# A change to a kernel

A Trainium2 kernel in raw Bass. Each change is traced through the code before it is run; then its result is given, and at the end why.

## The inputs

From the reference program:

~~~python
kernel_name = 'mk_adaln_d1_jaxref_r8_d071d9'
_drawn_inputs = setup_inputs
def setup_inputs(seed: int=0):
    np.random.seed(seed)
    _w = jnp.asarray
    def _L0_attn_setup():
        import jax, jax.numpy as jnp
        import numpy as np
        BLOCK_H = 32
        BLOCK_W = 32
        N_FEAT = 512
        K_FEAT = 512
        key = jax.random.key(seed)
        k1, k2, k3 = jax.random.split(key, 3)
        data = jax.random.normal(k1, (4, 128, K_FEAT), dtype=jnp.float32)
        weight = jax.random.normal(k2, (N_FEAT, K_FEAT), dtype=jnp.float32) * 0.02
        nb, kb = (N_FEAT // BLOCK_H, K_FEAT // BLOCK_W)
        block_pattern = jax.random.randint(k3, (nb, kb), 0, 2, dtype=jnp.int32)
        mask = jnp.repeat(jnp.repeat(block_pattern, BLOCK_H, axis=0), BLOCK_W, axis=1)
        return {'data': data, 'weight': weight, 'mask': mask}
    _L0_attn_in = _L0_attn_setup()
    def _L0_ffn_setup():
        import jax, jax.numpy as jnp
        import numpy as np
        HIDDEN = 512
        INTER = 1376
        SPARSITY = 0.5
        def _ternary_weight(key, out_dim, in_dim, sparsity):
            k_mask, k_sign = jax.random.split(key)
            nonzero = jax.random.bernoulli(k_mask, 1.0 - sparsity, (out_dim, in_dim))
            sign = jnp.where(jax.random.bernoulli(k_sign, 0.5, (out_dim, in_dim)), 1.0, -1.0)
            return (nonzero * sign).astype(jnp.float32)
        key = jax.random.key(seed)
        kx, kg, ku, kd, ksg, ksu, ksd = jax.random.split(key, 7)
        x = jax.random.normal(kx, (4, 256, HIDDEN), dtype=jnp.float32)
        Wg = _ternary_weight(kg, INTER, HIDDEN, SPARSITY)
        Wu = _ternary_weight(ku, INTER, HIDDEN, SPARSITY)
        Wd = _ternary_weight(kd, HIDDEN, INTER, SPARSITY)
        ag = jax.random.uniform(ksg, (INTER,), dtype=jnp.float32, minval=0.5, maxval=1.5) / np.sqrt(HIDDEN)
        au = jax.random.uniform(ksu, (INTER,), dtype=jnp.float32, minval=0.5, maxval=1.5) / np.sqrt(HIDDEN)
        ad = jax.random.uniform(ksd, (HIDDEN,), dtype=jnp.float32, minval=0.5, maxval=1.5) / np.sqrt(INTER)
        return {'x': x, 'Wg': Wg, 'Wu': Wu, 'Wd': Wd, 'ag': ag, 'au': au, 'ad': ad}
    _L0_ffn_in = _L0_ffn_setup()
    _L0_c = _w((lambda *s: np.random.randn(*s).astype(np.float32) * 0.05)(2, 512))
    _L0_wmod = _w((lambda *s: np.random.randn(*s).astype(np.float32) * 0.05)(512, 6 * 512) * 512 ** (-0.5))
    _d = {'L0_attn_data': _L0_attn_in['data'], 'L0_attn_weight': _L0_attn_in['weight'], 'L0_attn_mask': _L0_attn_in['mask'], 'L0_ffn_Wg': _L0_ffn_in['Wg'], 'L0_ffn_Wu': _L0_ffn_in['Wu'], 'L0_ffn_Wd': _L0_ffn_in['Wd'], 'L0_ffn_ag': _L0_ffn_in['ag'], 'L0_ffn_au': _L0_ffn_in['au'], 'L0_ffn_ad': _L0_ffn_in['ad'], 'L0_c': _L0_c, 'L0_wmod': _L0_wmod}
    _x0 = _d['L0_attn_data']
    _d['L0_attn_data'] = jax.random.normal(jax.random.fold_in(jax.random.key(seed), 1), (2, 512, 512), dtype=_x0.dtype)
    del _x0
    return _d
def setup_inputs(seed=0):
    import zlib
    import numpy as np
    out = dict(_drawn_inputs(seed))
    spreads = {}
    factors = {'L0_ffn_ag': 3.044, 'L0_ffn_au': 3.55, 'L0_ffn_ad': 3.581}
    for name, (base, spread) in spreads.items():
        noise = np.random.default_rng([zlib.crc32(name.encode()), seed]).standard_normal(out[name].shape)
        drawn = base * np.exp(spread * noise) if base else spread * noise
        out[name] = jnp.asarray(drawn.astype(out[name].dtype))
    for name, factor in factors.items():
        out[name] = (out[name] * factor).astype(out[name].dtype)
    return out
~~~

## The kernel

This version passes the check below. Parts that the changes do not touch are left out, as marked.

~~~python
from contextlib import ExitStack
import concourse.bass as bass
from concourse import mybir
F32 = mybir.dt.float32
F32R = mybir.dt.float32r
I32 = mybir.dt.int32
U16 = mybir.dt.uint16
U8 = mybir.dt.uint8
ALU = mybir.AluOpType
ACT = mybir.ActivationFunctionType
AX_X = mybir.AxisListType.X
AX_XY = mybir.AxisListType.XY
P = 128
D = 512
KT = D // P
NB = 2
TT = 4
SEQ = TT * P
F = 1376
C = -(-F // P)
FT = F - (C - 1) * P
BLK = 32
NBLK = D // BLK
EPS = 1e-5
GATE_MIN = 0.25
STEPS = NB * C
WARM_UP = 17
BY_POOL = TT
SETS = KT + 2
BLOCKS = [2, 2, 2, 2, KT, 3 * KT]
MOST = max(BLOCKS)
H1_CHUNK = C + -NB * KT * SEQ // (3 * D)
LAG = 2
HELD = 4
HALF = D // 2
SHIFT = BLK + NB
CHECKS_AT = {0: 1, 1: 1, 2: 1, 3: 2}
GROUPS = [(0, 5), (5, C)]
GROUP_OF = [g for g, (a, b) in enumerate(GROUPS) for _ in range(a, b)]
def gu_bank(s, u):
    return 3 if (s, u) == (1, 1) else (2 * s + u + 2) % 3
def adaln_block(nc, x, att_w, att_mask, cond, mod_ln1, mod_ln2, mod_gate, w_gu, w_gu_tail, w_down,
                scales, scales_tail, down_scale, out):
    with ExitStack() as ctx:
        def sb(name, shape, dt=F32):
            return ctx.enter_context(nc.sbuf_tensor(name, shape, dt))
        def sem(name):
            return ctx.enter_context(nc.semaphore(name))
        xt = sb("xt", [P, NB * TT, D])
        xn = sb("xn", [P, TT, D])
# ... lines 51 to 56 left out
        rows = sb("rows", [P, 3, P])
# ... lines 58 to 62 left out
        adc = sb("adc", [P, KT])
        gcol = sb("gcol", [P, 2, KT, NB])
        gscr = sb("gscr", [P, 2, KT, NB])
        grow = sb("grow", [KT * NB, P])
        gate_line = nc.dram_tensor("gate_line", (NB, KT, P), F32, kind="Internal").ap()
        condt = sb("condt", [P, KT, NB])
        sc = sb("sc", [P, KT, MOST * SHIFT])
        ident = sb("ident", [P, P])
        blkones = sb("blkones", [P, P])
        onerow = sb("onerow", [P, 1])
        onecol = sb("onecol", [P, 1])
        msum = sb("msum", [P, KT, NBLK])
        keep = sb("keep", [P, KT, NBLK])
        colv = sb("colv", [P, 2, KT, NB])
        modc = sb("modc", [P, 2, KT, 4])
        bns = sb("bns", [P, 2 * NB, TT, 6])
        mv = sb("mv", [P, 2 * NB, TT, 2])
        veps = sb("veps", [P, 2 * NB, TT])
        rstd = sb("rstd", [P, 2 * NB, TT])
        mhalf = sb("mhalf", [P, TT])
        chk = sb("chk", [P, C])
        flagv = sb("flagv", [P, len(GROUPS)])
        flags = sb("flags", [1, len(GROUPS)], I32)
        gates = maskt[:, :, :].bitcast(F32)
        xq = modw[:, 0, :, :].rearrange("p t (j k c) -> p t j k c", j=P // BLK, k=KT)
        xb = modw[:, 1, :, :].rearrange("p t (i k c) -> p t i k c", i=P // BLK, k=KT)
        h1 = wffn[:, H1_CHUNK:C, :].rearrange("p c n -> p (c n)")[:, 0:NB * KT * SEQ]\
            .rearrange("p (b k t) -> p b k t", b=NB, k=KT)
        silu_g = awork[:, 0:2, :]
        inner = awork[:, 2:4, :]
        def raw_gu(c, u, k):
            return wffn[:, c, (u * KT + k) * P:(u * KT + k + 1) * P]
        def raw_d(c):
            return wffn[:, c, 2 * D:3 * D]
        def whi_d(s):
            return ht[:, 0, 1, 0, :] if s == STEPS - 1 else whi_dn[:, s % 3, :]
        def inner_part(s, part):
            return ht[:, 0, 0, part, :] if s == STEPS - 1 else in_split[:, s % 3, part, :]
        bank = [ctx.enter_context(nc.psum_tensor(f"bank{i}", [P, D], F32)) for i in range(8)]
        d_cond = sem("d_cond")
        d_x = [sem(f"d_x{t}") for t in range(NB * TT)]
        d_ln1 = [sem(f"d_ln1_{k}") for k in range(KT)]
        d_att = [sem(f"d_att{k}") for k in range(KT)]
        d_mask = [sem(f"d_mask{k}") for k in range(KT)]
        d_ln2 = [sem(f"d_ln2_{k}") for k in range(2)]
        d_gate = [sem(f"d_gate{k}") for k in range(2)]
        d_ffn = [sem(f"d_ffn{c}") for c in range(C)]
        d_small = sem("d_small")
        d_out = sem("d_out")
        zeroed = sem("zeroed")
        tail_zero = sem("tail_zero")
        ident_z = sem("ident_z")
        ident_ok = sem("ident_ok")
        consts_ok = sem("consts_ok")
        silu_c = sem("silu_c")
        rows_done = sem("rows_done")
        rows_copied = sem("rows_copied")
        cols_done = sem("cols_done")
        cols_ok = sem("cols_ok")
        modc_ok = sem("modc_ok")
        gate_s = sem("gate_s")
        gate_a = sem("gate_a")
# ... lines 125 to 130 left out
        d_gates = sem("d_gates")
# ... lines 132 to 139 left out
        xn_ok = sem("xn_ok")
        xt_done = sem("xt_done")
# ... lines 142 to 146 left out
        x1_ok = sem("x1_ok")
# ... lines 148 to 155 left out
        up_mm = sem("up_mm")
        silu_ok = sem("silu_ok")
        inner_ok = sem("inner_ok")
        in_hi = sem("in_hi")
        in_lo = sem("in_lo")
        down_mm = sem("down_mm")
        acc_mm = sem("acc_mm")
        acc_read = sem("acc_read")
        out_ok = sem("out_ok")
        out_last = sem("out_last")
        half_mm = sem("half_mm")
        half_read = sem("half_read")
        def wait_down(eng, s):
            if s % C == C - 1:
                eng.wait_ge(acc_mm, TT * (s // C + 1))
            else:
                eng.wait_ge(down_mm, s - s // C + 1)
        block = ctx.enter_context(nc.Block())
        @block.sync
        def _(sp):
            for t in range(TT):
                sp.dma_start(xt[:, t, :], x[t * P:(t + 1) * P, :]).then_inc(d_x[t], 16)
            def load_att(k):
                sp.dma_start(maskt[:, k, :], att_mask[k * P:(k + 1) * P, :]).then_inc(d_mask[k], 16)
                sp.dma_start(modw[:, k // 2, 2 * (k % 2):2 * (k % 2) + 2, :], mod_ln1[k])\
                  .then_inc(d_ln1[k], 16)
                sp.dma_start(awork[:, k, :], att_w[k * P:(k + 1) * P, :]).then_inc(d_att[k], 16)
            def load_x(t):
                sp.dma_start(xt[:, t, :], x[t * P:(t + 1) * P, :]).then_inc(d_x[t], 16)
            for k in range(KT):
                load_att(k)
            for t in range(TT, NB * TT):
                load_x(t)
            sp.dma_start(modw[:, 2, :, :], mod_gate[0]).then_inc(d_gate[0], 16)
            sp.wait_ge(rows_done, 2)
            sp.dma_start(modw[:, 0, :, :], mod_ln2[0]).then_inc(d_ln2[0], 16)
            for c in range(C):
                if c == H1_CHUNK:
                    sp.wait_ge(att_done, NB * TT)
                if c == 1:
                    sp.wait_ge(rows_done, 4)
                    sp.dma_start(modw[:, 1, :, :], mod_ln2[1]).then_inc(d_ln2[1], 16)
                    sp.wait_ge(rows_done, KT + 1)
                    sp.dma_start(modw[:, 2, :, :], mod_gate[1]).then_inc(d_gate[1], 16)
                if c < C - 1:
                    sp.dma_start(wffn[:, c, 0:2 * D], w_gu[c]).then_inc(d_ffn[c], 16)
                    sp.dma_start(raw_d(c), w_down[c * P:(c + 1) * P, :]).then_inc(d_ffn[c], 16)
                else:
                    sp.wait_ge(tail_zero, 1)
                    sp.dma_start(wffn[:, c, 0:2 * D].rearrange("p (n i) -> p n i", i=P)[:, :, 0:FT],
                                 w_gu_tail).then_inc(d_ffn[c], 16)
                    sp.dma_start(wffn[0:FT, c, 2 * D:3 * D], w_down[c * P:F, :])\
                      .then_inc(d_ffn[c], 16)
            sp.wait_ge(xn_ok, 4 * TT)
            for j in range(P // BLK):
                for i in range(P // BLK):
                    sp.dma_start(modw[BLK * j:BLK * (j + 1), 1, :, i * P:(i + 1) * P],
                                 modw[BLK * i:BLK * (i + 1), 0, :, j * P:(j + 1) * P]).then_inc(d_blocks[j], 16)
            sp.wait_ge(grow_ok, 1)
            for b in range(NB):
                sp.dma_start(gate_line[b], grow[b * KT:(b + 1) * KT, :]).then_inc(d_line, 16)
            sp.wait_ge(d_line, 16 * NB)
            sp.wait_ge(msum_ok, KT)
            sp.dma_start(gates[:, NB:2 * NB, :].rearrange("p b n -> p (b n)"),
                         gate_line.rearrange("b k i -> (b k i)").partition_broadcast(P))\
              .then_inc(d_gates, 16)
            for n in range(BY_POOL):
                sp.wait_ge(out_ok, n + 1)
                sp.dma_start(out[n * P:(n + 1) * P, :], xt[:, n, :]).then_inc(d_out, 16)
            sp.wait_ge(d_out, 16 * (NB * TT + 1))
        @block.gpsimd
        def _(pool):
            pool.memset(ident[:, :], 0.0).then_inc(ident_z, 1)
            pool.memset(mhalf[:, :], -0.5).then_inc(ident_z, 1)
            pool.wait_ge(ident_z, 2)
            pool.affine_select(out=ident[:, :], in_=ident[:, :], compare_op=ALU.not_equal, fill=1.0,
                               base=0, pattern=[[-1, P]], channel_multiplier=1).then_inc(ident_ok, 1)
            def inverse_deviation(q, half):
                two = slice(2 * half, 2 * half + 2)
                pool.wait_ge(stats_ok, TT * q + 2 * half + 2)
                pool.tensor_scalar(veps[:, q, two], mv[:, q, two, 1], EPS, None, ALU.add)\
                    .then_inc(veps_ok, 1)
                pool.wait_ge(veps_ok, 2 * q + half + 1)
                pool.tensor_tensor(rstd[:, q, two], veps[:, q, two], mhalf[:, 0:2], ALU.pow)\
                    .then_inc(rstd_ok, 1)
            def mask_weights(k):
                if k == 0:
                    pool.wait_ge(xn_ok, TT)
                pool.wait_ge(d_att[k], 16)
                pool.wait_ge(keep_ok, k + 1)
                w = awork[:, k, :].rearrange("p (b i) -> p b i", i=BLK)
                pool.tensor_tensor(w, w, keep[:, k, :].unsqueeze(2).to_broadcast([P, NBLK, BLK]),
                                   ALU.mult).then_inc(masked, 1)
            def add_to_x(b, t):
                n = b * TT + t
                pool.wait_ge(att_read, n + 1)
                pool.tensor_tensor(xt[:, n, :], xt[:, n, :], xn[:, t, :], ALU.add).then_inc(x1_ok, 1)
            inverse_deviation(0, 0)
            inverse_deviation(0, 1)
            for k in range(KT):
                mask_weights(k)
            inverse_deviation(1, 0)
            inverse_deviation(1, 1)
            for b in range(NB):
                for t in range(TT):
                    add_to_x(b, t)
                inverse_deviation(2 + b, 0)
                inverse_deviation(2 + b, 1)
                if b == 0:
                    pool.wait_ge(att_done, NB * TT)
                    pool.memset(wffn[:, C - 1, :], 0.0).then_inc(tail_zero, 1)
            for n in range(BY_POOL):
                pool.wait_ge(acc_read, n + 1)
                pool.tensor_tensor(xt[:, n, :], xt[:, n, :], xn[:, n % TT, :], ALU.add)\
                    .then_inc(out_ok, 1)
        @block.scalar
        def _(act):
            act.dma_start(condt[:, :, :], cond).then_inc(d_cond, 16)
            act.dma_start(scal[:, 0:C - 1, :], scales).then_inc(d_small, 16)
            act.dma_start(adc[:, :], down_scale).then_inc(d_small, 16)
            act.wait_ge(zeroed, 2)
            act.dma_start(scal[0:FT, C - 1, :], scales_tail).then_inc(d_small, 16)
            act.wait_ge(d_cond, 16)
            act.wait_ge(zeroed, 3)
            act.activation(sc[:, :, :].rearrange("p j (i m) -> p j i m", m=SHIFT)[:, :, :, 0:NB],
                           condt[:, :, :].unsqueeze(2).to_broadcast([P, KT, MOST, NB]), ACT.Silu)\
               .then_inc(silu_c, 1)
            ROWS_BANK = [6, 6, 6, 6, 6, 2]
            ROWS_SLOT = [0, 1, 0, 1, 2, 0]
            ROWS_LAST = {2: 0, 3: 1, 5: 2}
            def copy_rows(n):
                act.wait_ge(rows_done, n + 1)
                if n in ROWS_LAST:
                    act.wait_ge(cols_done, ROWS_LAST[n] + 1)
                if n == KT:
                    act.activation(rows[:, ROWS_SLOT[n], :], bank[ROWS_BANK[n]][:, 0:P], ACT.Copy)\
                       .then_inc(rows_copied, 1)
                else:
                    if n == 0:
                        act.wait_ge(consts_ok, 6)
                    act.activation(rows[:, ROWS_SLOT[n], :], bank[ROWS_BANK[n]][:, 0:P], ACT.Identity,
                                   bias=onerow[:, 0:1]).then_inc(rows_copied, 1)
            def copy_gate(n, src):
                act.wait_ge(gate_done, n + 1)
                act.wait_ge(msum_ok, KT)
                act.activation(gates[:, n, :], src[:, :], ACT.Copy).then_inc(gate_ok, 1)
            def modulate(n):
                q, k = divmod(n, KT)
                layer, b = divmod(q, NB)
                act.wait_ge(xt_done, n + 1)
                act.wait_ge(modc_ok, k + 1 if layer == 0 else KT + 1)
                if q < 2:
                    dst = h1[:, b, k, :]
                else:
                    dst = hbuf[:, n % 2, :]
                    if n >= 10:
                        act.wait_ge(h_lo, n - 9)
                src = bank[4 + n % 2][:, :] if q < 2 else bank[n % 2][:, :] if q == 2 else xn[:, k, :]
                act.activation(dst, src, ACT.Identity,
                               bias=modc[:, layer, k, 2 + b:3 + b],
                               scale=modc[:, layer, k, b:b + 1]).then_inc(h_ok, 1)
            def check_chunk(c):
                act.wait_ge(d_ffn[c], 32)
                if c == C - 1:
                    act.wait_ge(tail_zero, 1)
                if c:
                    act.wait_ge(checked, c)
                low = wffn[:, c, :].bitcast(U16).rearrange("p (n h) -> p n h", h=2)[:, :, 0]
                act.activation(junk[:, :], low, ACT.Copy, accum_out=chk[:, c:c + 1])\
                   .then_inc(checked, 1)
            def round_gu(s):
                act.wait_ge(d_ffn[s % C], 32)
                if s >= 2:
                    act.wait_ge(up_mm, s - 1)
                act.activation(whi_gu[:, s % 2, :], wffn[:, s % C, 0:2 * D], ACT.Copy)\
                   .then_inc(wgu_hi, 1)
            def round_d(s):
                if s == STEPS - 1:
                    act.wait_ge(up_mm, C)
                elif s >= 3:
                    wait_down(act, s - 3)
                act.activation(whi_d(s), raw_d(s % C), ACT.Copy).then_inc(wd_hi, 1)
            for k in range(KT):
                copy_rows(k)
# ... lines 340 to 359 left out
            for s in range(STEPS):
# ... lines 361 to 372 left out
                round_d(s)
                if s > 0:
                    for _ in range(CHECKS_AT.get(s, 0)):
                        check_chunk(next(check_at))
                if s == 5:
                    act.wait_ge(gate_done, NB + 1)
                    act.activation(grow[:, :], bank[3][0:KT * NB, 0:P], ACT.Copy).then_inc(grow_ok, 1)
                if 6 <= s < 10:
                    modulate(6 + s)
            for n in range(BY_POOL, NB * TT - 1):
                act.wait_ge(out_last, n - BY_POOL + 1)
                act.dma_start(out[n * P:(n + 1) * P, :], xt[:, n, :]).then_inc(d_out, 16)
            n = NB * TT - 1
            for i in range(2):
                cols = slice(i * HALF, (i + 1) * HALF)
                act.wait_ge(out_last, n - BY_POOL + 1 + i)
                act.dma_start(out[n * P:(n + 1) * P, cols], xt[:, n, cols]).then_inc(d_out, 16)
        @block.vector
        def _(dve):
            dve.memset(blkones[:, :], 0.0).then_inc(zeroed, 1)
            dve.memset(scal[:, C - 1, :], 0.0).then_inc(zeroed, 1)
            dve.memset(sc[:, :, :], 0.0).then_inc(zeroed, 1)
            dve.wait_ge(zeroed, 3)
            for g in range(P // BLK):
                s = slice(g * BLK, (g + 1) * BLK)
                dve.memset(blkones[s, s], 1.0).then_inc(consts_ok, 1)
            dve.memset(onecol[:, :], 1.0).then_inc(consts_ok, 1)
            scale_rows = ident[:, 0:2 * KT * NB].rearrange("p (k v b) -> p v b k", v=2, b=NB)[:, 0, :, :]
            dve.wait_ge(ident_ok, 1)
            dve.tensor_reduce(onerow[:, :], scale_rows, AX_XY, ALU.add).then_inc(consts_ok, 1)
            def stats(q, t):
                n = q * TT + t
                if q < 2:
                    dve.wait_ge(d_x[n], 16)
                else:
                    dve.wait_ge(x1_ok, n - NB * TT + 1)
                dve.bn_stats(bns[:, q, t, :], xt[:, n % (NB * TT), :]).then_inc(bn_done, 1)
                dve.wait_ge(bn_done, n + 1)
                dve.bn_aggr(mv[:, q, t, :], bns[:, q, t, :]).then_inc(stats_ok, 1)
            def normalise(q, tiles=range(TT)):
                if q:
                    dve.wait_ge(xt_done, TT * q)
                if q >= 2:
                    dve.wait_ge(x1_ok, TT * (q - 1))
                if q == 3:
                    dve.wait_ge(rows_done, SETS)
                for t in tiles:
                    if t % 2 == 0:
                        dve.wait_ge(rstd_ok, 2 * q + t // 2 + 1)
                        dve.wait_ge(stats_ok, TT * q + t + 2)
                    dst, src = xn[:, t, :], xt[:, q % NB * TT + t, :]
                    if q == 3:
                        dst = xq[:, t, :, :, :].rearrange("p j k c -> p k j c")
                        src = src.rearrange("p (k j c) -> p k j c", k=KT, c=BLK)
                    dve.tensor_scalar(dst, src, mv[:, q, t, 0:1], rstd[:, q, t:t + 1],
                                      ALU.subtract, ALU.mult).then_inc(xn_ok, 1)
            def transpose_blocks(k):
                for j in range(P // BLK):
                    dve.wait_ge(d_blocks[j], 16 * (P // BLK))
                dve.wait_ge(xt_done, 3 * TT)
                dve.transpose(xn[:, k, :].rearrange("p (t i c) -> p t i c", t=TT, c=BLK), xb[:, :, :, k, :])\
                   .then_inc(xt_done, 1)
            def sum_mask(k):
                dve.wait_ge(d_mask[k], 16)
                dve.tensor_reduce(msum[:, k, :], maskt[:, k, :].rearrange("p (b i) -> p b i", i=BLK),
                                  AX_X, ALU.add).then_inc(msum_ok, 1)
            def keep_blocks(k):
                dve.wait_ge(blk_done, k + 1)
                dve.tensor_scalar(keep[:, k, :], bank[7][:, 0:NBLK], 0.0, None, ALU.is_gt)\
                   .then_inc(keep_ok, 1)
            def sum_columns(use, src, first, count, dst):
                dve.wait_ge(cols_done, use + 1)
                part = src[:, 0:P].rearrange("p (j r) -> p r j", r=BLK)[:, first * NB:(first + count) * NB, :]
                return dve.tensor_reduce(dst, part, AX_X, ALU.add)
            def mod_columns(n):
                if n < KT:
                    sum_columns(n, bank[7], 0, 2, modc[:, 0, n, :]).then_inc(modc_ok, 1)
                else:
                    sum_columns(KT + 1, bank[3], 0, 2 * KT, modc[:, 1, :, :].rearrange("p k v -> p (k v)"))\
                        .then_inc(modc_ok, 1)
            def gate_sums(layer):
                sum_columns(KT + layer, bank[3 if layer else 7], 2 * KT * layer, KT,
                            colv[:, layer, :, :].rearrange("p i b -> p (i b)")).then_inc(cols_ok, 1)
            def split(n):
                b, k = divmod(n - NB * KT, KT)
                i = n - NB * KT + 1
                dve.wait_ge(h_ok, n + 1)
                dve.tensor_copy(ht[:, b, k, 0, :], hbuf[:, n % 2, :]).then_inc(h_hi, 1)
                dve.wait_ge(h_hi, i)
                dve.tensor_tensor(ht[:, b, k, 1, :], hbuf[:, n % 2, :],
                                  ht[:, b, k, 0, :].bitcast(F32), ALU.subtract).then_inc(h_lo, 1)
            def guard_gate(layer):
                dve.wait_ge(cols_ok, layer + 1)
                g = colv[:, layer, :, :]
                half_sign, gate = gscr[:, layer, :, :], gcol[:, layer, :, :]
                dve.tensor_scalar(half_sign, g, 0.0, 0.5, ALU.is_ge, ALU.subtract)\
                   .then_inc(gate_s, 1)
                dve.wait_ge(gate_s, layer + 1)
                dve.scalar_tensor_tensor(gate, half_sign, 2.0, g, ALU.mult, ALU.mult)\
                   .then_inc(gate_a, 1)
                dve.wait_ge(gate_a, layer + 1)
                dve.scalar_tensor_tensor(gate, gate, GATE_MIN, half_sign, ALU.max, ALU.mult)\
                   .then_inc(gate_m, 1)
                if layer == 1:
                    dve.wait_ge(gate_m, 2)
                    dve.wait_ge(d_small, 48)
                    by_batch = gscr[:, layer, :, :].rearrange("p k b -> p (k b)")\
                        .rearrange("p (b k) -> p k b", b=NB)
                    dve.tensor_tensor(by_batch, gate, adc[:, :].unsqueeze(2).to_broadcast([P, KT, NB]),
                                      ALU.mult).then_inc(gcol_ok, 1)
            def gate_linear(b, t):
                n = b * TT + t
                dve.wait_ge(att_done, n + 1)
                dve.wait_ge(gate_ok, b + 1)
                dve.wait_ge(xt_done, TT * NB + TT * b)
                if b:
                    dve.wait_ge(x1_ok, TT)
                dve.scalar_tensor_tensor(xn[:, t, :], bank[4 * b + t][:, :], 2.0, gates[:, b, :],
                                         ALU.mult, ALU.mult).then_inc(att_read, 1)
            def flag_vector(g):
                a, z = GROUPS[g]
                dve.wait_ge(checked, z)
                dve.tensor_reduce(flagv[:, g:g + 1], chk[:, a:z], AX_X, ALU.max)\
                   .then_inc(flagv_ok, 1)
            def read_flag(g):
                dve.wait_ge(flag_done, g + 1)
                dve.tensor_scalar(flags[0:1, g:g + 1], bank[3][0:1, 0:1], 0.0, None, ALU.is_gt)\
                   .then_inc(flag_ok, 1)
# ... lines 501 to 519 left out
            def gate_ffn(b, t):
                n = b * TT + t
                dve.wait_ge(acc_mm, n + 1)
                dve.wait_ge(d_gates, 16)
                dve.wait_ge(h_ok, 4 * TT)
                if b:
                    dve.wait_ge(out_ok, TT)
                dve.scalar_tensor_tensor(xn[:, t, :], bank[4 + t][:, :], 2.0, gates[:, 2 + b, :],
                                         ALU.mult, ALU.mult).then_inc(acc_read, 1)
            for t in range(TT):
                stats(0, t)
            sum_mask(0)
            normalise(0, (0, 1))
            keep_blocks(0)
            normalise(0, (2, 3))
            mod_columns(0)
            sum_mask(1)
            keep_blocks(1)
            sum_mask(2)
            mod_columns(1)
            keep_blocks(2)
            sum_mask(3)
            mod_columns(2)
            keep_blocks(3)
            stats(1, 0)
            stats(1, 1)
            stats(1, 2)
            mod_columns(3)
            stats(1, 3)
            normalise(1)
            gate_sums(0)
            guard_gate(0)
            for t in range(TT):
                gate_linear(0, t)
            for t in range(TT):
                stats(2, t)
            normalise(2)
            mod_columns(4)
            gate_sums(1)
            split(8)
            flag_vector(0)
            split(9)
            read_flag(0)
            split(10)
            split(11)
            for s in range(STEPS):
                if s == 0:
                    for t in range(TT):
# ... lines 568 to 581 left out
                    guard_gate(1)
                if 5 <= s < 9:
                    transpose_blocks(s - 5)
                if 6 <= s < 10:
                    split(6 + s)
                if s == C + LAG - 1:
                    for t in range(TT):
                        gate_ffn(0, t)
            for t in range(TT - 1):
                n = TT + t
                gate_ffn(1, t)
                dve.wait_ge(acc_read, n + 1)
                dve.tensor_tensor(xt[:, n, :], xt[:, n, :], xn[:, t, :], ALU.add)\
                   .then_inc(out_last, 1)
            n = NB * TT - 1
            for i, src in enumerate((bank[7], bank[3])):
                cols = slice(i * HALF, (i + 1) * HALF)
                dve.wait_ge(half_mm, i + 1)
                dve.scalar_tensor_tensor(xn[:, TT - 1, cols], src[:, cols], 2.0, gates[:, 3, cols],
                                         ALU.mult, ALU.mult).then_inc(half_read, 1)
                dve.wait_ge(half_read, i + 1)
                dve.tensor_tensor(xt[:, n, cols], xt[:, n, cols], xn[:, TT - 1, cols], ALU.add)\
                   .then_inc(out_last, 1)
        @block.tensor
        def _(pe):
            def mod_rows(n, sources, dst):
                if n == 0:
                    pe.wait_ge(silu_c, 1)
                each = BLOCKS[n] // len(sources)
                for i in range(BLOCKS[n]):
                    for j in range(KT):
                        last = pe.matmul(dst[BLK * j:BLK * (j + 1), 0:P], sc[:, j, i * BLK:(i + 1) * BLK],
                                         sources[i // each](j)[:, i % each * P:(i % each + 1) * P],
                                         start=(i == 0), stop=(i == BLOCKS[n] - 1))
                last.then_inc(rows_done, 1)
            def rows_ln1(k):
                pe.wait_ge(d_ln1[k], 16)
                if k:
                    pe.wait_ge(rows_copied, k)
                m = modw[:, k // 2, 2 * (k % 2):2 * (k % 2) + 2, :].rearrange("p a n -> p (a n)")
                mod_rows(k, [lambda j: m[:, j * (D // 2):(j + 1) * (D // 2)]], bank[6])
            def columns(slot, dst):
                pe.transpose(dst[:, 0:P], rows[:, slot, :], ident[:, :]).then_inc(cols_done, 1)
            def columns_ln1(k):
                pe.wait_ge(rows_copied, k + 1)
                pe.wait_ge(keep_ok, k + 1)
                columns(k % 2, bank[7])
            def mask_blocks(k):
                pe.wait_ge(msum_ok, k + 1)
                pe.wait_ge(consts_ok, 6)
                if k:
                    pe.wait_ge(modc_ok, k)
                pe.matmul(bank[7][:, 0:NBLK], blkones[:, :], msum[:, k, :], start=True, stop=True)\
                  .then_inc(blk_done, 1)
            def transposes(n):
                q, k = divmod(n, KT)
                dst = bank[4 + n % 2] if q < 2 else bank[n % 2]
                if k == 0:
                    pe.wait_ge(xn_ok, TT * (q + 1))
                if q == 2 and k < 2:
                    pe.wait_ge(att_read, k + 1)
                elif n >= 2:
                    pe.wait_ge(h_ok, n - 1)
                for t in range(TT):
                    last = pe.transpose(dst[:, t * P:(t + 1) * P], xn[:, t, k * P:(k + 1) * P],
                                        ident[:, :])
                last.then_inc(xt_done, 1)
            def linear(b, k, t):
# ... lines 650 to 660 left out
                if k == KT - 1:
                    last.then_inc(att_done, 1)
            def gate_all(layer, b, dst):
                for k in range(KT):
                    last = pe.transpose(dst[:, k * P:(k + 1) * P],
                                        gcol[:, layer, k, b:b + 1].to_broadcast([P, P]),
                                        ident[:, :])
                last.then_inc(gate_done, 1)
            def flag_sum(g):
                pe.wait_ge(flagv_ok, g + 1)
                pe.matmul(bank[3][0:1, 0:1], flagv[:, g:g + 1], onecol[:, :], start=True, stop=True)\
                  .then_inc(flag_done, 1)
            general = []
            def load_flag(g):
                pe.wait_ge(flag_ok, g + 1)
                general.append(pe.value_load(flags[0:1, g:g + 1], min_val=0, max_val=1))
            def gate_up_product(s, u, k, part, native):
                b, c = divmod(s, C)
                w = whi_gu[:, s % 2, (u * KT + k) * P:(u * KT + k + 1) * P]
                h = ht[:, b, k, part, :]
                if native:
                    w, h = raw_gu(c, u, k), h.bitcast(F32)
                return pe.matmul(bank[gu_bank(s, u)][:, :], w, h, start=(k == 0 and part == 0),
                                 stop=(k == KT - 1 and part == 1))
            def gate_up_first():
                pe.wait_ge(wgu_hi, 1)
                pe.wait_ge(modc_ok, KT + 1)
                pe.wait_ge(h_ok, 11)
                def products(native):
                    for k in range(KT):
                        for part in range(2):
                            pe.wait_ge(h_lo if part else h_hi, k + 1)
                            for u in range(2):
                                last = gate_up_product(0, u, k, part, native)
                                if k == KT - 1 and part == 1:
                                    last.then_inc(up_mm if u else gate_mm, 1)
                with pe.If(general[0]):
                    products(True)
                with pe.Else():
                    products(False)
            def gate_up(s):
                b, c = divmod(s, C)
                pe.wait_ge(wgu_hi, s + 1)
                def products(native):
                    for u, done in ((0, gate_mm), (1, up_mm)):
                        if u == 1 and s > 1:
                            pe.wait_ge(silu_ok, s)
                        for k in range(KT):
                            if c == 0 and u == 0:
                                pe.wait_ge(h_lo, TT * b + k + 1)
                            for part in range(2):
                                last = gate_up_product(s, u, k, part, native)
                        last.then_inc(done, 1)
                if s == 1:
                    pe.wait_ge(h_ok, 12)
# ... lines 716 to 748 left out
            def down(s):
# ... lines 750 to 752 left out
                if c == 0:
                    if b == 0:
                        pe.wait_ge(att_read, 2 * TT)
                    else:
                        pe.wait_ge(acc_read, TT)
                        pe.wait_ge(h_ok, 4 * TT)
                def products(native):
                    for t in range(TT - b):
                        down_product(s, t, native)
                    if b == 1:
                        for i in range(2):
                            down_half(s, i, native)
# ... lines 765 to 791 left out
            def gate_rows():
                pe.wait_ge(d_gate[0], 16)
                pe.wait_ge(rows_copied, KT)
                mod_rows(KT, [lambda j: modw[:, 2, j, :]], bank[6])
            def gate_columns():
                pe.wait_ge(rows_copied, KT + 1)
                pe.wait_ge(modc_ok, KT)
                columns(2, bank[7])
            def gate_first(b):
                pe.wait_ge(gate_m, 1)
                gate_all(0, b, bank[6 + b])
            pe.wait_ge(ident_ok, 1)
            for _ in range(WARM_UP):
                pe.matmul(bank[0][:, 0:P], ident[:, :], ident[:, :], start=True, stop=True)
            mask_blocks(0)
            rows_ln1(0)
            columns_ln1(0)
            transposes(0)
            transposes(1)
            mask_blocks(1)
            between = {
                (0, 0): [lambda: rows_ln1(1)],
                (0, 1): [lambda: columns_ln1(1), lambda: transposes(2)],
                (0, 2): [lambda: mask_blocks(2)],
                (0, 3): [lambda: rows_ln1(2)],
                (1, 0): [lambda: columns_ln1(2), lambda: mask_blocks(3)],
                (1, 1): [lambda: rows_ln1(3)],
                (1, 2): [lambda: transposes(3)],
                (1, 3): [lambda: columns_ln1(3)],
                (2, 3): [gate_rows],
                (3, 0): [lambda: transposes(4), gate_columns],
                (3, 1): [lambda: transposes(5)],
                (3, 2): [lambda: gate_first(0), lambda: transposes(6)],
                (3, 3): [lambda: transposes(7), lambda: gate_first(1)],
            }
            for k in range(KT):
# ... lines 828 to 831 left out
            for k in range(KT):
                for t in range(TT):
# ... lines 834 to 841 left out
                    if (k, t) == (1, 2):
                        pe.wait_ge(rows_copied, SETS)
                        pe.wait_ge(att_read, 4)
                        columns(0, bank[3])
# ... lines 846 to 848 left out
                    if (k, t) == (2, 3):
                        transposes(10)
                        pe.wait_ge(modc_ok, KT + 1)
                        flag_sum(0)
                    if (k, t) == (3, 0):
# ... lines 854 to 873 left out
def kernel(L0_attn_data, L0_attn_weight, L0_attn_mask, L0_ffn_Wg, L0_ffn_Wu, L0_ffn_Wd, L0_ffn_ag,
# ... lines 875 to 878 left out
    def c_(a):
        return np.ascontiguousarray(a)
# ... lines 881 to 884 left out
    def ln_weights(scale, shift):
        w = wmod[:, :, [scale, shift], :].reshape(KT, P, 2, KT, P)
        return w.transpose(3, 1, 0, 2, 4)
# ... lines 888 to 908 left out
    args = [nc.dram_tensor(f"in_{name}", a.shape, mybir.dt.from_np(a.dtype), kind="ExternalInput").ap()
            for name, a in arrays.items()]
    args.append(nc.dram_tensor("out_0", (NB * SEQ, D), F32, kind="ExternalOutput").ap())
# ... lines 912 to 915 left out
~~~

## The check

Each version is built for the chip and then run in the instruction-level simulator with its race detector on. The run must end, and the outputs must be finite and agree with the reference within bounds. A version can fail by a data race, a semaphore race, a deadlock, NaN or inf, wrong values, a read of memory that it has not written, or a refusal by the build. The simulator fills memory that was never written with NaN and refuses most reads of bytes that still belong to an earlier tile. The race detector takes semaphore waits and drains, with what follows from them, as order. Queue order serves between TensorE's matmuls and transposes, except in the row-tile case below; on another engine it does not order a compute instruction's write after an earlier compute instruction's read, whatever the distance. It also counts as data races, when nothing orders them, two engines on one PSUM bank and 32-partition quadrant, reads included; two matmuls from different row tiles of one tiling mode into one bank and quadrant; and two Pool instructions in which different Q7 cores both read or both write the same 16 partitions, the cores being counted from each operand's start partition. A wait on an engine's compute instruction covers its earlier compute instructions. Most reads of SBUF or PSUM bytes last written under another tensor's name are refused, padding included.

## Change 1, to the kernel above

~~~diff
--- before.py
+++ after.py
@@ -9,7 +9,6 @@
 ALU = mybir.AluOpType
 ACT = mybir.ActivationFunctionType
 AX_X = mybir.AxisListType.X
-AX_XY = mybir.AxisListType.XY
 P = 128
 D = 512
 KT = D // P
@@ -69,11 +68,11 @@
         sc = sb("sc", [P, KT, MOST * SHIFT])
         ident = sb("ident", [P, P])
         blkones = sb("blkones", [P, P])
-        onerow = sb("onerow", [P, 1])
+        oneplus = sb("oneplus", [P, 2 * KT * NB])
         onecol = sb("onecol", [P, 1])
         msum = sb("msum", [P, KT, NBLK])
         keep = sb("keep", [P, KT, NBLK])
-        colv = sb("colv", [P, 2, KT, NB])
+        colv = sb("colv", [P, SETS, MOST, NB])
         modc = sb("modc", [P, 2, KT, 4])
         bns = sb("bns", [P, 2 * NB, TT, 6])
         mv = sb("mv", [P, 2 * NB, TT, 2])
@@ -109,6 +108,8 @@
         d_ffn = [sem(f"d_ffn{c}") for c in range(C)]
         d_small = sem("d_small")
         d_out = sem("d_out")
+        d_x1 = [sem(f"d_x1_{t}") for t in range(TT)]
+        d_add = [sem(f"d_add{n}") for n in range(TT + 1)]
         zeroed = sem("zeroed")
         tail_zero = sem("tail_zero")
         ident_z = sem("ident_z")
@@ -162,7 +163,6 @@
         acc_mm = sem("acc_mm")
         acc_read = sem("acc_read")
         out_ok = sem("out_ok")
-        out_last = sem("out_last")
         half_mm = sem("half_mm")
         half_read = sem("half_read")
         def wait_down(eng, s):
@@ -211,6 +211,10 @@
                 for i in range(P // BLK):
                     sp.dma_start(modw[BLK * j:BLK * (j + 1), 1, :, i * P:(i + 1) * P],
                                  modw[BLK * i:BLK * (i + 1), 0, :, j * P:(j + 1) * P]).then_inc(d_blocks[j], 16)
+            sp.wait_ge(x1_ok, NB * TT)
+            for t in range(TT):
+                n = TT + t
+                sp.dma_start(out[n * P:(n + 1) * P, :], xt[:, n, :]).then_inc(d_x1[t], 16)
             sp.wait_ge(grow_ok, 1)
             for b in range(NB):
                 sp.dma_start(gate_line[b], grow[b * KT:(b + 1) * KT, :]).then_inc(d_line, 16)
@@ -222,7 +226,7 @@
             for n in range(BY_POOL):
                 sp.wait_ge(out_ok, n + 1)
                 sp.dma_start(out[n * P:(n + 1) * P, :], xt[:, n, :]).then_inc(d_out, 16)
-            sp.wait_ge(d_out, 16 * (NB * TT + 1))
+            sp.wait_ge(d_out, 16 * TT)
         @block.gpsimd
         def _(pool):
             pool.memset(ident[:, :], 0.0).then_inc(ident_z, 1)
@@ -239,8 +243,6 @@
                 pool.tensor_tensor(rstd[:, q, two], veps[:, q, two], mhalf[:, 0:2], ALU.pow)\
                     .then_inc(rstd_ok, 1)
             def mask_weights(k):
-                if k == 0:
-                    pool.wait_ge(xn_ok, TT)
                 pool.wait_ge(d_att[k], 16)
                 pool.wait_ge(keep_ok, k + 1)
                 w = awork[:, k, :].rearrange("p (b i) -> p b i", i=BLK)
@@ -268,6 +270,20 @@
                 pool.wait_ge(acc_read, n + 1)
                 pool.tensor_tensor(xt[:, n, :], xt[:, n, :], xn[:, n % TT, :], ALU.add)\
                     .then_inc(out_ok, 1)
+            for t in range(TT - 1):
+                n = TT + t
+                pool.wait_ge(d_x1[t], 16)
+                pool.wait_ge(acc_read, n + 1)
+                pool.dma_start(out[n * P:(n + 1) * P, :], xn[:, t, :], accum_op=ALU.add).then_inc(d_add[t], 16)
+            n = NB * TT - 1
+            pool.wait_ge(d_x1[TT - 1], 16)
+            for i in range(2):
+                cols = slice(i * HALF, (i + 1) * HALF)
+                pool.wait_ge(half_read, i + 1)
+                pool.dma_start(out[n * P:(n + 1) * P, cols], xn[:, TT - 1, cols], accum_op=ALU.add)\
+                    .then_inc(d_add[TT - 1 + i], 16)
+            for done in d_add:
+                pool.wait_ge(done, 16)
         @block.scalar
         def _(act):
             act.dma_start(condt[:, :, :], cond).then_inc(d_cond, 16)
@@ -287,14 +303,8 @@
                 act.wait_ge(rows_done, n + 1)
                 if n in ROWS_LAST:
                     act.wait_ge(cols_done, ROWS_LAST[n] + 1)
-                if n == KT:
-                    act.activation(rows[:, ROWS_SLOT[n], :], bank[ROWS_BANK[n]][:, 0:P], ACT.Copy)\
-                       .then_inc(rows_copied, 1)
-                else:
-                    if n == 0:
-                        act.wait_ge(consts_ok, 6)
-                    act.activation(rows[:, ROWS_SLOT[n], :], bank[ROWS_BANK[n]][:, 0:P], ACT.Identity,
-                                   bias=onerow[:, 0:1]).then_inc(rows_copied, 1)
+                act.activation(rows[:, ROWS_SLOT[n], :], bank[ROWS_BANK[n]][:, 0:P], ACT.Copy)\
+                   .then_inc(rows_copied, 1)
             def copy_gate(n, src):
                 act.wait_ge(gate_done, n + 1)
                 act.wait_ge(msum_ok, KT)
@@ -379,27 +389,19 @@
                     act.activation(grow[:, :], bank[3][0:KT * NB, 0:P], ACT.Copy).then_inc(grow_ok, 1)
                 if 6 <= s < 10:
                     modulate(6 + s)
-            for n in range(BY_POOL, NB * TT - 1):
-                act.wait_ge(out_last, n - BY_POOL + 1)
-                act.dma_start(out[n * P:(n + 1) * P, :], xt[:, n, :]).then_inc(d_out, 16)
-            n = NB * TT - 1
-            for i in range(2):
-                cols = slice(i * HALF, (i + 1) * HALF)
-                act.wait_ge(out_last, n - BY_POOL + 1 + i)
-                act.dma_start(out[n * P:(n + 1) * P, cols], xt[:, n, cols]).then_inc(d_out, 16)
         @block.vector
         def _(dve):
             dve.memset(blkones[:, :], 0.0).then_inc(zeroed, 1)
             dve.memset(scal[:, C - 1, :], 0.0).then_inc(zeroed, 1)
             dve.memset(sc[:, :, :], 0.0).then_inc(zeroed, 1)
-            dve.wait_ge(zeroed, 3)
+            dve.memset(oneplus[:, :], 0.0).then_inc(zeroed, 1)
+            dve.wait_ge(zeroed, 4)
             for g in range(P // BLK):
                 s = slice(g * BLK, (g + 1) * BLK)
                 dve.memset(blkones[s, s], 1.0).then_inc(consts_ok, 1)
             dve.memset(onecol[:, :], 1.0).then_inc(consts_ok, 1)
-            scale_rows = ident[:, 0:2 * KT * NB].rearrange("p (k v b) -> p v b k", v=2, b=NB)[:, 0, :, :]
-            dve.wait_ge(ident_ok, 1)
-            dve.tensor_reduce(onerow[:, :], scale_rows, AX_XY, ALU.add).then_inc(consts_ok, 1)
+            ones = oneplus[:, :].rearrange("p (g v b) -> p g v b", g=KT, v=2)[:, :, 0, :]
+            dve.memset(ones, 1.0).then_inc(consts_ok, 1)
             def stats(q, t):
                 n = q * TT + t
                 if q < 2:
@@ -440,19 +442,21 @@
                 dve.wait_ge(blk_done, k + 1)
                 dve.tensor_scalar(keep[:, k, :], bank[7][:, 0:NBLK], 0.0, None, ALU.is_gt)\
                    .then_inc(keep_ok, 1)
-            def sum_columns(use, src, first, count, dst):
+            def sum_columns(use, src):
                 dve.wait_ge(cols_done, use + 1)
-                part = src[:, 0:P].rearrange("p (j r) -> p r j", r=BLK)[:, first * NB:(first + count) * NB, :]
-                return dve.tensor_reduce(dst, part, AX_X, ALU.add)
+                part = src[:, 0:P].rearrange("p (j r) -> p r j", r=BLK)[:, 0:BLOCKS[use] * NB, :]
+                dve.tensor_reduce(colv[:, use, 0:BLOCKS[use], :].rearrange("p i b -> p (i b)"), part, AX_X, ALU.add)\
+                   .then_inc(cols_ok, 1)
+                dve.wait_ge(cols_ok, use + 1)
             def mod_columns(n):
-                if n < KT:
-                    sum_columns(n, bank[7], 0, 2, modc[:, 0, n, :]).then_inc(modc_ok, 1)
-                else:
-                    sum_columns(KT + 1, bank[3], 0, 2 * KT, modc[:, 1, :, :].rearrange("p k v -> p (k v)"))\
-                        .then_inc(modc_ok, 1)
-            def gate_sums(layer):
-                sum_columns(KT + layer, bank[3 if layer else 7], 2 * KT * layer, KT,
-                            colv[:, layer, :, :].rearrange("p i b -> p (i b)")).then_inc(cols_ok, 1)
+                use = n if n < KT else n + 1
+                count = 2 if n < KT else 2 * KT
+                sum_columns(use, bank[7 if n < KT else 3])
+                dve.wait_ge(consts_ok, 6)
+                dst = modc[:, 0, n, :] if n < KT else \
+                    modc[:, 1, :, :].rearrange("p k v -> p (k v)")
+                dve.tensor_tensor(dst, colv[:, use, 0:count, :].rearrange("p i b -> p (i b)"),
+                                  oneplus[:, 0:count * NB], ALU.add).then_inc(modc_ok, 1)
             def split(n):
                 b, k = divmod(n - NB * KT, KT)
                 i = n - NB * KT + 1
@@ -462,8 +466,11 @@
                 dve.tensor_tensor(ht[:, b, k, 1, :], hbuf[:, n % 2, :],
                                   ht[:, b, k, 0, :].bitcast(F32), ALU.subtract).then_inc(h_lo, 1)
             def guard_gate(layer):
-                dve.wait_ge(cols_ok, layer + 1)
-                g = colv[:, layer, :, :]
+                if layer == 0:
+                    sum_columns(KT, bank[7])
+                dve.wait_ge(cols_ok, KT + layer + 1)
+                first = 2 * KT * layer
+                g = colv[:, KT + layer, first:first + KT, :]
                 half_sign, gate = gscr[:, layer, :, :], gcol[:, layer, :, :]
                 dve.tensor_scalar(half_sign, g, 0.0, 0.5, ALU.is_ge, ALU.subtract)\
                    .then_inc(gate_s, 1)
@@ -532,8 +539,8 @@
             normalise(0, (0, 1))
             keep_blocks(0)
             normalise(0, (2, 3))
+            sum_mask(1)
             mod_columns(0)
-            sum_mask(1)
             keep_blocks(1)
             sum_mask(2)
             mod_columns(1)
@@ -547,7 +554,6 @@
             mod_columns(3)
             stats(1, 3)
             normalise(1)
-            gate_sums(0)
             guard_gate(0)
             for t in range(TT):
                 gate_linear(0, t)
@@ -555,7 +561,6 @@
                 stats(2, t)
             normalise(2)
             mod_columns(4)
-            gate_sums(1)
             split(8)
             flag_vector(0)
             split(9)
@@ -588,20 +593,12 @@
                     for t in range(TT):
                         gate_ffn(0, t)
             for t in range(TT - 1):
-                n = TT + t
                 gate_ffn(1, t)
-                dve.wait_ge(acc_read, n + 1)
-                dve.tensor_tensor(xt[:, n, :], xt[:, n, :], xn[:, t, :], ALU.add)\
-                   .then_inc(out_last, 1)
-            n = NB * TT - 1
             for i, src in enumerate((bank[7], bank[3])):
                 cols = slice(i * HALF, (i + 1) * HALF)
                 dve.wait_ge(half_mm, i + 1)
                 dve.scalar_tensor_tensor(xn[:, TT - 1, cols], src[:, cols], 2.0, gates[:, 3, cols],
                                          ALU.mult, ALU.mult).then_inc(half_read, 1)
-                dve.wait_ge(half_read, i + 1)
-                dve.tensor_tensor(xt[:, n, cols], xt[:, n, cols], xn[:, TT - 1, cols], ALU.add)\
-                   .then_inc(out_last, 1)
         @block.tensor
         def _(pe):
             def mod_rows(n, sources, dst):
@@ -809,12 +806,13 @@
             transposes(0)
             transposes(1)
             mask_blocks(1)
+            rows_ln1(1)
             between = {
-                (0, 0): [lambda: rows_ln1(1)],
-                (0, 1): [lambda: columns_ln1(1), lambda: transposes(2)],
-                (0, 2): [lambda: mask_blocks(2)],
-                (0, 3): [lambda: rows_ln1(2)],
-                (1, 0): [lambda: columns_ln1(2), lambda: mask_blocks(3)],
+                (0, 0): [lambda: columns_ln1(1), lambda: transposes(2)],
+                (0, 1): [lambda: mask_blocks(2)],
+                (0, 2): [lambda: rows_ln1(2)],
+                (0, 3): [lambda: columns_ln1(2)],
+                (1, 0): [lambda: mask_blocks(3)],
                 (1, 1): [lambda: rows_ln1(3)],
                 (1, 2): [lambda: transposes(3)],
                 (1, 3): [lambda: columns_ln1(3)],
~~~

### Trace

1. The diff in order.
   - `AX_XY` goes. `onerow` [P,1] becomes `oneplus` [P,16]. `colv` grows to [P,6,12,2].
   - Semaphores `d_x1[4]` and `d_add[5]` are new; `out_last` goes.
   - SP: after the block moves it waits `x1_ok` 8 and sends `xt[4..7]` to `out`. Its last wait is now `d_out` 64.
   - Pool: `mask_weights` loses `xn_ok`. Accumulating DMAs from `xn` to `out` are added, with waits.
   - ACT: `copy_rows` is a plain Copy without the `consts_ok` wait. The output DMAs go.
   - DVE: `oneplus` memsets; `zeroed` counts to 4; the `ident_ok` wait goes. `sum_columns` writes `colv` and counts `cols_ok`; `mod_columns` adds `oneplus`. `gate_sums` goes; `guard_gate(0)` sums. `sum_mask(1)` precedes `mod_columns(0)`. The final adds to `xt` go.
   - PE: `rows_ln1(1)` moves ahead of the loop and four `between` entries move a slot earlier.

2. Constants. `zeroed` is raised by four DVE memsets in order: `blkones`, `scal`, `sc`, `oneplus`. ACT's waits of 2 and 3 still name `scal` and `sc`. DVE waits 4 before `ones` overwrites parts of `oneplus`. `consts_ok` gets 4 (diagonal blocks) + 1 (`onecol`) + 1 (`ones`) = 6, so `mask_blocks` and `mod_columns` still meet 6. The `ident_ok` wait served only the `scale_rows` read, which is gone; PE has its own.

3. Is the +1 added at the right places? `oneplus` as (g v b) = (4,2,2) holds 1 at v=0: indices 0,1,4,5,8,9,12,13. For n=0, count is 2 and the flat `colv` index is i*2+b: scale at 0,1 and shift at 2,3. `modulate` reads scale at `b` and bias at `2 + b`, which agrees. For n=4, use is 5, count 8, 16 values into modc (k v). Formerly each of rows 0 to 15 with v=0 received one bias, on the j=0 group only, so the sum over j added 1 once. The result is the same apart from rounding.

4. Counts of `cols_ok`. DVE order is use 0,1,2,3 (`mod_columns(0..3)`), use 4 in `guard_gate(0)`, use 5 in `mod_columns(4)`. Each waits `cols_done` use+1, raised by `columns_ln1(0..3)`, `gate_columns`, then `columns(0, bank[3])`. Increments and waits go 1 to 6. `guard_gate(1)` waits 6, and its slice `colv[:, 5, 8:12, :]` is [P,4,2], as `gscr` needs. Layer 0 takes `colv[:, 4, 0:4, :]`. Use 5 writes 12 blocks, so blocks 8 to 11 are written. The read after the write in `mod_columns` is behind `dve.wait_ge(cols_ok, use + 1)`.

5. Are banks 7 and 3 released too early? `mask_blocks(k)` waits `modc_ok` k, raised by the add after the reduce of bank 7. `gate_columns` waits `modc_ok` 4. `gate_first(1)` rewrites bank 7 after `gate_m` 1, which follows `guard_gate(0)`'s sum. `flag_sum(0)` rewrites bank 3 after `modc_ok` 5 and `flagv_ok` 1; both follow the only reduce of bank 3 for use 5. Nothing is left reading.

6. PE reorder, tested for a cycle. `rows_ln1(1)` needs `d_ln1[1]` and `rows_copied` 1; the latter needs `rows_done` 1, issued earlier. It rewrites bank 6 after ACT's copy.
   - (0,0): `columns_ln1(1)` needs `rows_copied` 2 and `keep_ok` 2. The latter needs `blk_done` 2 from the earlier `mask_blocks(1)`, which needs `modc_ok` 1 and `msum_ok` 2; DVE runs `sum_mask(1)`, `mod_columns(0)`, `keep_blocks(1)`, so both come. `transposes(2)` needs `h_ok` 1, resting on `modc_ok` 1.
   - (0,1): `mask_blocks(2)` needs `msum_ok` 3 and `modc_ok` 2; DVE supplies them after `cols_done` 2.
   - (0,2): `rows_ln1(2)` needs `rows_copied` 2.
   - (0,3): `columns_ln1(2)` needs `rows_copied` 3 and `keep_ok` 3. Copy 2 needs `cols_done` 1, long met.
   - (1,0): `mask_blocks(3)` needs `modc_ok` 3 and `msum_ok` 4, supplied after `cols_done` 3.
   No entry waits on a later one. ACT's interleaving and `linear` are partly left out.

7. What did Pool's `xn_ok` 4 wait protect? `mask_weights` touches `awork` and `keep`, covered by `d_att[k]` and `keep_ok`. Next come `veps` and `rstd` slots 1, which no one used before. Later `xt` writes wait `att_read` or `acc_read`, which follow the earlier statistics and normalise reads of those rows on DVE. No needed edge is lost.

8. ACT's lost `consts_ok` wait served only the `onerow` bias. `rows` slots keep their `cols_done` waits for slot reuse.

9. First write of output rows 4 to 7. SP waits `x1_ok` 8, so the Pool sums in `xt[4..7]` are complete. Does anything rewrite `xt[4..7]` while the DMA reads? The DVE adds are removed, Pool's last loop writes `xt[0..3]` only, and `normalise(3)` merely reads. `x1_ok` was already implied by `xn_ok` 16.

10. Accumulating DMAs. For t=0, Pool waits `d_x1[0]` 16, then `acc_read` 5; t=2 waits 7. `acc_read` totals 4 from batch 0 and 3 from `gate_ffn(1,0..2)`, so 7 is reached. The halves wait `d_x1[3]` 16 and `half_read` 1 and 2. The Trainium skill's DMA page says that nothing holds an accumulate's destination between its read and write, and to wait for the earlier DMA's semaphore: the plain writes are waited. The five accumulates hit distinct rows or distinct columns, so no two share bytes. They issue from GpSimd, which that page requires for accumulation.

11. Is `xn` stable under those reads? `gate_ffn(1,t)` writes it after `out_ok` 4, so Pool's batch 0 reads are over. The half writes follow that on DVE. Nothing writes `xn[:, t, :]` after its `acc_read`; the two halves are disjoint columns.

12. Ends. `d_out` receives 4 × 16 = 64, equal to SP's last wait. Each `d_add` gets one DMA of 16 and Pool waits all five; `d_x1` likewise, so no semaphore mixes DMAs. Names such as `d_x1_0` do not repeat `d_x1`.

13. Space. Growth is 60 B for `oneplus` and 576 − 64 = 512 B for `colv`, 572 B in all. Several declarations are left out, so no total can be formed; growth is small.

14. Weighing. The riskiest new access is the accumulate into `out` rows 4 to 7, closed by `pool.wait_ge(d_x1[t], 16)` with the `acc_read` and `half_read` waits. The reorder closes in step 6 and the counts in steps 2 and 4. What remains is unprinted code on ACT and in `linear`. The forecast is a pass.

Verdict before the run: it passes the check (chance of passing: 88 in 100).

### Result

The version passed the check. It also gave the right result on a Trainium2 chip.

## Why change 1 passed

A near version failed with a data race:

~~~text
RaceCondition: Single-core race (core 0)
READ(xn) without proper synchronization with prior op WRITE(xn) which is DVE instruction #118, but this READ is only synchronized with DVE instructions through #111. The current op is SDMA packets on SWDGE queue 0 (qPoolDynamic) engines 0,1,2,3,4,5,6,7,8,9,10,11,12,13,14,15 (#0 on engine 0).
Prior Instruction I-792 : DVE StreamTranspose wait:S[xt_done]>=12 out=[dt.float32@xn_set:[[2048, 128], [1, 512]]] in=[dt.float32@modw_set+2048:[[6144, 128], [128, 16], [1, 32]]]  update:S[xt_done]++1
[cut]
~~~

From that version to this one (the hunks that bear on the fault; 17 others are left out):

~~~diff
--- before.py
+++ after.py
@@ -212,4 +212,8 @@
                     sp.dma_start(modw[BLK * j:BLK * (j + 1), 1, :, i * P:(i + 1) * P],
                                  modw[BLK * i:BLK * (i + 1), 0, :, j * P:(j + 1) * P]).then_inc(d_blocks[j], 16)
+            sp.wait_ge(x1_ok, NB * TT)
+            for t in range(TT):
+                n = TT + t
+                sp.dma_start(out[n * P:(n + 1) * P, :], xt[:, n, :]).then_inc(d_x1[t], 16)
             sp.wait_ge(grow_ok, 1)
             for b in range(NB):
@@ -265,10 +267,22 @@
                     pool.wait_ge(att_done, NB * TT)
                     pool.memset(wffn[:, C - 1, :], 0.0).then_inc(tail_zero, 1)
-            pool.wait_ge(d_gates, 16)
-            pool.dma_start(out[0:P, :], xn[:, 0, :], accum_op=ALU.add).then_inc(d_out, 16)
             for n in range(BY_POOL):
                 pool.wait_ge(acc_read, n + 1)
                 pool.tensor_tensor(xt[:, n, :], xt[:, n, :], xn[:, n % TT, :], ALU.add)\
                     .then_inc(out_ok, 1)
+            for t in range(TT - 1):
+                n = TT + t
+                pool.wait_ge(d_x1[t], 16)
+                pool.wait_ge(acc_read, n + 1)
+                pool.dma_start(out[n * P:(n + 1) * P, :], xn[:, t, :], accum_op=ALU.add).then_inc(d_add[t], 16)
+            n = NB * TT - 1
+            pool.wait_ge(d_x1[TT - 1], 16)
+            for i in range(2):
+                cols = slice(i * HALF, (i + 1) * HALF)
+                pool.wait_ge(half_read, i + 1)
+                pool.dma_start(out[n * P:(n + 1) * P, cols], xn[:, TT - 1, cols], accum_op=ALU.add)\
+                    .then_inc(d_add[TT - 1 + i], 16)
+            for done in d_add:
+                pool.wait_ge(done, 16)
         @block.scalar
         def _(act):
~~~

The easiest place to break is the source of the new accumulating DMAs. Each reads `xn[:, t, :]`, a buffer that DVE fills several times: `normalise`, `gate_linear`, `transpose_blocks`, then `gate_ffn`. What keeps the read right is `pool.wait_ge(acc_read, n + 1)`, and `pool.wait_ge(half_read, i + 1)` for the last tile. Value 5 of `acc_read` is raised by `gate_ffn(1, 0)` itself, and a wait on an engine's compute instruction covers its earlier compute instructions, so the transposes are covered too.

The near version shows the loss. It issued `pool.dma_start(out[0:P, :], xn[:, 0, :], accum_op=ALU.add)` after only `pool.wait_ge(d_gates, 16)`. That wait follows the gate line, not `transpose_blocks`. The message names the pair: the SWDGE read of `xn` against DVE instruction #118, a StreamTranspose writing 512 elements per partition at offset 0 of `xn`, while the read was ordered only through #111.

The destination needs order as well. `pool.wait_ge(d_x1[t], 16)` puts each accumulate behind SP's plain write of the same rows. The DMA skill page gives that rule: nothing holds an accumulate's destination between its read and its write. The near message does not test this side. The read-order rule comes from the check and the message.

The trace in hindsight. Steps 10 and 11 decided it: `acc_read` reaches 4 + 3 = 7, the waits run 5 to 7, `half_read` gives 1 and 2, and each plain write is awaited through its own `d_x1`. 

The pass settles, for the runs made, the doubt over the reordered PE queue in step 6, where `linear` and part of ACT's interleaving are left out. It also settles that the build found space, which step 13 could not total; its growth recounts to 60 + 512 = 572 bytes. Step 11's claim that nothing later writes `xn` can be read on DVE, where every line after the `gate_ffn(1, t)` loop is printed; only for ACT did it rest on left-out lines. The chip run gave the right result as well.

To carry over. When an add is replaced by an accumulating DMA, check two waits on the issuing engine: one on the last writer of the source tile, and one on the full completion count of the plain write to the same destination rows.
